# A change to a kernel

A Trainium2 kernel in raw Bass. Each change is traced through the code before it is run; then its result is given, and at the end why.

## The inputs

The reference program's inputs, by name, type and shape:

~~~text
x: float32 [256, 512]
src: int32 [4352]
dst: int32 [4352]
edge_weight: float32 [4352]
L0_gnn_W: float32 [512, 512]
L0_gnn_b: float32 [512]
L0_mix_W_qkv: float32 [512, 1536]
L0_mix_random_matrix: float32 [64, 32]
L0_mix_W_out: float32 [512, 512]
L0_mix_b_out: float32 [512]
L0_ffn_Wg: float32 [512, 8]
L0_ffn_bg: float32 [8]
L0_ffn_W1: float32 [8, 512, 64]
L0_ffn_b1: float32 [8, 64]
L0_ffn_W2: float32 [8, 64, 512]
L0_ffn_b2: float32 [8, 512]
L1_gnn_weight: float32 [512, 512]
L1_gnn_bias: float32 [512]
L1_mix_w_qkv: float32 [1536, 512]
L1_mix_b_qkv: float32 [1536]
L1_mix_w_proj: float32 [512, 512]
L1_mix_b_proj: float32 [512]
L1_mix_w_feat: float32 [256, 512]
L1_ffn_ln1_g: float32 [512]
L1_ffn_ln1_b: float32 [512]
L1_ffn_Wr: float32 [512, 64]
L1_ffn_codebook: float32 [64, 64]
L1_ffn_W1: float32 [64, 512, 64]
L1_ffn_b1: float32 [64, 64]
L1_ffn_W2: float32 [64, 64, 512]
L1_ffn_b2: float32 [64, 512]
L1_ffn_Ws1: float32 [512, 1024]
L1_ffn_bs1: float32 [1024]
L1_ffn_Ws2: float32 [1024, 512]
L1_ffn_bs2: float32 [512]
L1_ffn_ffln_g: float32 [512]
L1_ffn_ffln_b: float32 [512]
L1_ffn_Wf1: float32 [512, 64]
L1_ffn_bf1: float32 [64]
L1_ffn_Wf2: float32 [64, 512]
L1_ffn_bf2: float32 [512]
~~~

## The kernel

This version passes the check below. Parts that the changes do not touch are left out, as marked.

~~~python
from contextlib import ExitStack
import numpy as np
import concourse.bass as bass
from concourse import mybir
ALU = mybir.AluOpType
ACT = mybir.ActivationFunctionType
F32 = mybir.dt.float32
F32R = mybir.dt.float32r
F16 = mybir.dt.float16
I32 = mybir.dt.int32
U32 = mybir.dt.uint32
P = 128
T = 256
D = 512
NT = T // P
KT = D // P
EDGES = 4352
ET = EDGES // P
HEADS = 8
HD = D // HEADS
FD = HD // 2
E0 = 8
E1 = 64
DFF = 64
M1 = 256
SHARED_GROUPS = 2
GROUPS = SHARED_GROUPS + E1 * DFF // D
LN_EPS = 1e-5
NORM_EPS = 1e-6
DENOM_EPS = 1e-8
# ... lines 31 to 36 stand in the diff
SLOTS = 4
RAWS = 3
UNSPLIT = 2
V0, GNN0, OUT0, UP0, DOWN0, GNN1, K1, Q1, V1, PROJ1, FFN1 = range(11)
STATIC_AT = K1
def ffn1_blocks():
    order = [("up", 0)]
    for g in range(GROUPS):
        if g + 1 < GROUPS:
            order.append(("up", g + 1))
        order.append(("down", g))
    return order
FFN1_ORDER = ffn1_blocks()
BLOCKS = FFN1 + len(FFN1_ORDER)
# ... lines 51 to 57 left out
SM_R, SM_WG = 0, HD
SMALL = HD + KT * E0
ST_FEAT, ST_RF = 0, KT * M1
ROW_GNN0, ROW_OUT0 = 3, 4
ROW_GNN1, ROW_PROJ1, ROW_V1, ROW_SH, ROW_F2 = 0, 1, 2, 3, 4
NORMS = (("ln0", 2), ("z", 2), ("ln1", 2), ("ln2", 2), ("ln4", 2), ("ln3", 2), ("ln5", 2))
LN = (("ln0", 2), ("ln1", 2), ("ln2", 2), ("ln3", 2), ("ln5", 2))
CUTS = (("ln0", 2), ("fold", 4), ("q", 1), ("k", 1), ("v", 2), ("adj", 2), ("pr", 2), ("kv", 1), ("z", 2), ("ln1", 2),
        ("ln2", 2), ("sup", 2), ("k1", 2), ("q1", 2), ("kp", 1), ("v1", 2), ("qp", 1), ("kv1", 2), ("y1", 2),
        ("ln4", 2), ("ln5", 2))
SERIES = {
    "bn": LN, "mv": LN, "var": LN, "rstd": LN, "xn": NORMS,
    "turned": tuple(n for n in NORMS if n[0] != "ln3"), "hi": CUTS, "lo": CUTS, "affine": (("ln4", 4), ("ln5", 4)), "affine2": (("ln4", 4), ("ln5", 4)),
# ... lines 71 to 77 stand in the diff
    before = 0
    for other, times in SERIES.get(what, ()):
        if other == stage:
            return f"all_{what}", before
        before += times
    return name, 0
def nth(name, n):
    return series(name)[1] + n
def last_use(i):
    if i < FFN1:
        return (("v_done", 2), ("g_done", 2), ("o_done", 2), ("ffn0_up", 2),
                ("ffn0_out", 2), ("s_done", 2), ("k1_done", 2), ("q1_done", 2), ("v1_done", 2), ("p1_done", 2))[i]
    kind, g = FFN1_ORDER[i - FFN1]
    return f"ffn1_{kind}", 2 * g + 2
def gnn_kernel(nc, x, src, dst, ew, stream, cols, small, bg, rows0, rows1, codebook, b2_0, b2_1, wf2, out):
    with ExitStack() as ctx:
        def sb(name, shape, dt=F32):
            return ctx.enter_context(nc.sbuf_tensor(name, shape, dt))
        sems = {}
        def sem(name):
            name = series(name)[0]
            if name not in sems:
                sems[name] = ctx.enter_context(nc.semaphore(name))
            return sems[name]
        bank = [ctx.enter_context(nc.psum_tensor(f"bank{i}", [P, 512], F32)) for i in range(8)]
        raw = sb("raw", [P, RAWS, 2048])
        w_hi = [sb(f"w_hi{i}", [P, 2048], F32R) for i in range(SLOTS)]
        w_lo = [sb(f"w_lo{i}", [P, 2048], F32R) for i in range(SLOTS)]
        st_hi = sb("static_hi", [P, 2048], F32R)
        st_lo = sb("static_lo", [P, 2048], F32R)
        xs = sb("xs", [P, NT, D])
        base = sb("base", [P, NT, D])
# ... lines 110 to 117 stand in the diff
        wide_lo = sb("wide_lo", [P, 2048], F32R)
        qf_hi = sb("qf_hi", [P, 512], F32R)
        qf_lo = sb("qf_lo", [P, 512], F32R)
        kf_hi = sb("kf_hi", [P, 512], F32R)
        kf_lo = sb("kf_lo", [P, 512], F32R)
        fa = sb("fa", [P, 1024])
        fb = sb("fb", [P, 1024])
        adj_hi = sb("adj_hi", [P, 2, 512], F32R)
        adj_lo = sb("adj_lo", [P, 2, 512], F32R)
        sel = sb("sel", [P, E1 * DFF], F16)
        rows = sb("rows", [P, 5, D])
        colsb = sb("colsb", [P, COLS])
        smr = sb("small_raw", [P, SMALL])
        b2s = sb("b2s", [P, D])
        cbs = sb("cbs", [64, E1])
        bgs = sb("bgs", [P, E0])
        ident = sb("ident", [P, P])
        iota = sb("iota", [P, T])
        blockmask = sb("blockmask", [P, 256])
        edge_i = sb("edge_i", [P, 2, ET], I32)
        edge_f = sb("edge_f", [P, 2, ET])
# ... lines 139 to 145 stand in the diff
        warm = sb("warm", [P, 2])
        st = sb("bnst", [P, NT, 6])
        mv = sb("mv", [P, NT, 2])
        ve = sb("ve", [P, NT])
# ... lines 150 to 156 stand in the diff
        nrm = sb("nrm", [P, 2, 8])
        rden = sb("rden", [P, 2, 8])
        lg = sb("logits", [P, NT, E1])
        pe_ = sb("expl", [P, NT, E0])
        top = sb("top", [P, NT, 8])
        topi = sb("topi", [P, NT, 8], U32)
        topf = sb("topf", [P, NT, 8])
        wk = sb("wk", [P, NT, 8])
        comb = sb("comb", [P, NT, P])
        comb2 = xn[:, 1, 0:NT * P].rearrange("p (n e) -> p n e", n=NT)
        combT = blockmask
        combT16 = iota[:, 0:T // 2].bitcast(F16)
        rT = xn[0:64, 0, 0:T]
        iota2 = smr[:, 0:64].bitcast(F16)
        deg = sb("deg", [P, NT])
        degr = sb("degr", [P, NT])
        block = ctx.enter_context(nc.Block())
        hots = (adj_hi[:, :, :].rearrange("p a b -> p (a b)"), adj_lo[:, :, :].rearrange("p a b -> p (a b)"),
                pr_hi[:, :], pr_lo[:, :])
        def flat(t):
            return t[:, :, :].rearrange("p a b -> p (a b)")
# ... lines 178 to 186 stand in the diff
        def _(sp):
            sp.dma_start(edge_i[:, 0, :], src).then_inc(sem("src_in"), 16)
            for tt in range(NT):
                sp.dma_start(xs[:, tt, :], x[tt * P:(tt + 1) * P, :]).then_inc(sem(f"x{tt}_in"), 16)
            def load(r):
                if r >= RAWS + UNSPLIT:
                    sp.wait_ge(sem("raw_used"), r - RAWS - UNSPLIT + 1)
                elif r >= RAWS:
                    sp.wait_ge(sem("fold_done"), nth("fold_done", 2 * (r - RAWS) + 2))
                sp.dma_start(raw[:, r % RAWS, :], stream[r]).then_inc(sem(f"raw_in{r % RAWS}"), 16)
            sp.dma_start(smr[:, :], small).then_inc(sem("small_in"), 16)
            load(0)
            sp.dma_start(bgs[:, :], bg[0, :].partition_broadcast(P)).then_inc(sem("bg_in"), 16)
# ... lines 200 to 218 left out
        def _(pool):
# ... lines 220 to 233 left out
            pool.iota(blockmask[:, :], [[1, 4], [0, HD]], 0, 0,
# ... lines 235 to 238 left out
            for tt in range(NT):
                pool.wait_ge(sem(f"x{tt}_in"), 16)
                pool.tensor_tensor(base[:, tt, :], xs[:, tt, :], rows[:, ROW_OUT0, :],
                                   ALU.add).then_inc(sem("base0"), 1)
            for tt in range(NT):
                pool.wait_ge(sem("base0"), tt + 1)
                pool.tensor_tensor(base[:, tt, :], base[:, tt, :], rows[:, ROW_GNN0, :],
                                   ALU.add).then_inc(sem("base0"), 1)
            def base1():
                pool.wait_ge(sem("rows1_in"), 16)
                for n, row in enumerate((ROW_GNN1, ROW_PROJ1)):
                    for tt in range(NT):
# ... lines 251 to 254 left out
                        pool.tensor_tensor(base[:, tt, :], (base if n else xs)[:, tt, :], rows[:, row, :],
                                           ALU.add).then_inc(sem("base1"), 1)
            def base2():
                pool.wait_ge(sem("rows2_in"), 16)
                for tt in range(NT):
                    pool.wait_ge(sem("ln3_xn"), nth("ln3_xn", tt + 1))
                    pool.tensor_tensor(base[:, tt, :], xs[:, tt, :], fa[:, tt * D:(tt + 1) * D],
                                       ALU.add).then_inc(sem("base2"), 1)
                for tt in range(NT):
                    pool.wait_ge(sem("base2"), tt + 1)
                    pool.tensor_tensor(base[:, tt, :], base[:, tt, :], rows[:, ROW_F2, :],
                                       ALU.add).then_inc(sem("base2"), 1)
            def low(i):
                pool.wait_ge(sem("hi_cut"), i + 1)
                pool.tensor_tensor(w_lo[i % SLOTS][:, :], raw[:, raw_index(i) % RAWS, :],
                                   f32(w_hi[i % SLOTS][:, :]), ALU.subtract).then_inc(sem("raw_used"), 1)
            def low_static():
                pool.wait_ge(sem("static_hi_cut"), 1)
                pool.tensor_tensor(st_lo[:, :], raw[:, RAW_STATIC % RAWS, :], f32(st_hi[:, :]),
                                   ALU.subtract).then_inc(sem("raw_used"), 1)
            for i in range(BLOCKS):
# ... lines 276 to 293 left out
                low(i)
            rsqrt("ln5")
            for tt in range(NT):
                pool.wait_ge(sem("hmoe"), tt + 1)
                pool.wait_ge(sem("base2"), 4)
                pool.tensor_tensor(base[:, tt, :], base[:, tt, :], fa[:, tt * D:(tt + 1) * D],
                                   ALU.add).then_inc(sem("base3"), 1)
# ... lines 301 to 303 left out
        def _(pe):
            def mm3(o, a_hi, a_lo, b_hi, b_lo, first, last):
                pe.matmul(o, a_hi, b_hi, start=first, stop=False)
                pe.matmul(o, a_hi, b_lo, start=False, stop=False)
                return pe.matmul(o, a_lo, b_hi, start=False, stop=last)
# ... lines 309 to 329 left out
            def tokens_out(tag, banks, i, tt, kts=range(KT)):
                weights_ready(pe, i)
                for kt in kts:
                    a = slice(kt * T + tt * P, kt * T + (tt + 1) * P)
                    b = slice(kt * D, (kt + 1) * D)
                    ins = mm3(bank[banks[tt]][:, :], xT_hi[:, a], xT_lo[:, a], w_hi[i % SLOTS][:, b],
# ... lines 336 to 351 left out
            def fold(n, m):
                pe.wait_ge(sem("small_in"), 16)
                pe.wait_ge(sem(f"raw_in{n}"), 16)
                for kt in range(KT):
                    a = slice(kt * D + m * P, kt * D + (m + 1) * P)
                    o = bank[2 + 2 * n + m // 2][:, (m % 2) * T + kt * HD:(m % 2) * T + (kt + 1) * HD]
                    ins = pe.matmul(o, raw[:, n, a], smr[:, SM_R:SM_R + HD], start=True, stop=True)
                if m % 2 == 1:
                    ins.then_inc(sem("fold_done"), 1)
            def query(m):
                pe.wait_ge(sem("ln0_lo"), nth("ln0_lo", 2))
                pe.wait_ge(sem("fold_lo"), nth("fold_lo", 2))
                for kt in range(KT):
                    a = slice(kt * 512 + m * P, kt * 512 + (m + 1) * P)
                    b = slice(kt * T, (kt + 1) * T)
                    ins = mm3(bank[2][:, m * T:(m + 1) * T], wide_hi[:, a], wide_lo[:, a], xT_hi[:, b], xT_lo[:, b],
# ... lines 368 to 370 left out
            def key(tt):
                pe.wait_ge(sem("fold_lo"), nth("fold_lo", 4))
                for kt in range(KT):
                    a = slice(kt * T + tt * P, kt * T + (tt + 1) * P)
                    b = slice(kt * 512 + T, kt * 512 + 2 * T)
                    ins = mm3(bank[3][:, tt * T:(tt + 1) * T], xT_hi[:, a], xT_lo[:, a], wide_hi[:, b],
# ... lines 377 to 388 left out
            for j in range(ET):
                edges(j)
                if j in (TURN_AT, TURN_AT + 1):
                    turn("ln0", j - TURN_AT)
                if FOLD_AT <= j < FOLD_AT + 2 * KT:
                    fold((j - FOLD_AT) // KT, (j - FOLD_AT) % KT)
                if j in (QUERY_AT, QUERY_AT + 1):
                    query(j - QUERY_AT)
                if j in (KEY_AT, KEY_AT + 1):
                    key(j - KEY_AT)
                if VALUE_AT <= j < VALUE_AT + NT * KT:
                    tokens_out("v_done", (4, 5), V0, (j - VALUE_AT) // KT, ((j - VALUE_AT) % KT,))
                if GNN_AT <= j < GNN_AT + NT * KT:
                    tokens_out("g_done", (6, 7), GNN0, (j - GNN_AT) // KT, ((j - GNN_AT) % KT,))
            pe.wait_ge(sem("k_lo"), nth("k_lo", 1))
# ... lines 404 to 418 stand in the diff
                    a = slice(part * T + tt * P, part * T + (tt + 1) * P)
                    b = slice(h * D, (h + 1) * D)
                    ins = mm3(bank[tt][:, :], adj_hi[:, h, a], adj_lo[:, h, a], pr_hi[:, b], pr_lo[:, b],
                              h == 0, h == 1)
                ins.then_inc(sem(tag), 1)
            keep_clock(6, 4, w_hi[OUT0 % SLOTS][:, :])
            pe.wait_ge(sem("pr_lo"), nth("pr_lo", 2))
# ... lines 426 to 433 stand in the diff
                for m in range(2):
                    a = slice(m * T + tt * P, m * T + (tt + 1) * P)
                    ins = mm3(bank[3][:, 64 + 8 * tt + 4 * m:68 + 8 * tt + 4 * m], qf_hi[:, a], qf_lo[:, a],
                              ks_hi[:, m, :], ks_lo[:, m, :], True, True)
            ins.then_inc(sem("norms_done"), 1)
            for tt in range(NT):
                for m in range(2):
                    a = slice(m * T + tt * P, m * T + (tt + 1) * P)
                    b = slice(m * 256, (m + 1) * 256)
                    ins = mm3(bank[4 + tt][:, b], qf_hi[:, a], qf_lo[:, a], xT_hi[:, b], xT_lo[:, b], True, True)
                ins.then_inc(sem("z_done"), 1)
            weights_ready(pe, OUT0)
            for tt in range(NT):
                turn("z", tt)
            for tt in range(NT):
                tokens_after("o_done", bank[2 + tt][:, :], OUT0, tt, v_hi, v_lo, "z")
# ... lines 450 to 457 left out
            def up_part(tag, i, g, j, mm):
                for kt in range(KT):
                    a = slice(kt * D + (2 * j + mm) * P, kt * D + (2 * j + mm + 1) * P)
                    b = slice(kt * T, (kt + 1) * T)
                    ins = mm3(bank[2 + j][:, mm * T:(mm + 1) * T], w_hi[i % SLOTS][:, a],
# ... lines 463 to 476 left out
            def down_part(i, g, tt, m, first):
                a = slice((g % 2) * 1024 + m * T + tt * P, (g % 2) * 1024 + m * T + (tt + 1) * P)
                b = slice(m * D, (m + 1) * D)
                return mm3(bank[tt][:, :], wide_hi[:, a], wide_lo[:, a], w_hi[i % SLOTS][:, b],
# ... lines 481 to 502 left out
            for tt in range(NT):
                turn("ln1", tt)
                keep_clock(4, 0, adj_hi[:, 0, :])
                pe.wait_ge(sem("ln1_full"), tt + 1)
                for kt in range(KT):
                    a = slice(kt * T + tt * P, kt * T + (tt + 1) * P)
                    b = slice(SM_WG + kt * E0, SM_WG + (kt + 1) * E0)
                    ins = pe.matmul(bank[4][:, 8 + tt * 8:16 + tt * 8], fb[:, a], smr[:, b], start=(kt == 0),
# ... lines 511 to 530 left out
            def turned_out(tag, banks, i):
                weights_ready(pe, i)
                for m in range(KT):
                    for kt in range(KT):
                        a = slice(kt * D + m * P, kt * D + (m + 1) * P)
                        b = slice(kt * T, (kt + 1) * T)
                        ins = mm3(bank[banks[m // 2]][:, (m % 2) * T:(m % 2 + 1) * T], w_hi[i % SLOTS][:, a],
# ... lines 538 to 542 left out
            def features(n, name, b):
                pe.wait_ge(sem(f"{name}_lo"), nth(f"{name}_lo", 2))
                for tt in range(NT):
                    for kt in range(KT):
                        a = slice(n * 1024 + kt * T + tt * P, n * 1024 + kt * T + (tt + 1) * P)
                        f = slice(ST_FEAT + kt * M1, ST_FEAT + (kt + 1) * M1)
                        ins = mm3(bank[b][:, tt * M1:(tt + 1) * M1], wide_hi[:, a], wide_lo[:, a], st_hi[:, f],
                                  st_lo[:, f], kt == 0, kt == KT - 1)
                ins.then_inc(sem(f"{name}_feat"), 1)
            def norms(name, sq, c):
                pe.wait_ge(sem(f"{name}_sum"), 2)
                for tt in range(NT):
                    ins = pe.matmul(bank[7][:, c + tt:c + tt + 1], sq[:, tt * P:(tt + 1) * P], ones32[:, 0:1],
# ... lines 556 to 567 left out
            for tt in range(NT):
                pe.wait_ge(sem("qp"), tt + 1)
                for m in range(2):
                    ins = pe.transpose(bank[3][:, m * T + tt * P:m * T + (tt + 1) * P],
                                       fb[:, tt * M1 + m * P:tt * M1 + (m + 1) * P], ident[:, :])
            ins.then_inc(sem("qp_turned"), 1)
            pe.wait_ge(sem("q1_nb"), 1)
            pe.wait_ge(sem("kp_lo"), nth("kp_lo", 1))
            pe.wait_ge(sem("v1_lo"), nth("v1_lo", 2))
            for m in range(2):
                for tt in range(NT):
                    a = slice(tt * M1 + m * P, tt * M1 + (m + 1) * P)
                    b = slice(tt * D, (tt + 1) * D)
# ... lines 581 to 591 stand in the diff
            pe.wait_ge(sem("kv1_lo"), nth("kv1_lo", 2))
            for kt in range(KT):
                for m in range(2):
                    a = slice(m * D + kt * P, m * D + (kt + 1) * P)
                    b = slice(m * T, (m + 1) * T)
                    ins = mm3(bank[4 + kt // 2][:, (kt % 2) * T:(kt % 2 + 1) * T], xT_hi[:, a], xT_lo[:, a],
# ... lines 598 to 610 stand in the diff
                parts = [(v_hi[:, kt * T + tt * P:kt * T + (tt + 1) * P], v_lo[:, kt * T + tt * P:kt * T + (tt + 1) * P],
                          w_hi[PROJ1 % SLOTS][:, kt * D:(kt + 1) * D], w_lo[PROJ1 % SLOTS][:, kt * D:(kt + 1) * D])
                         for kt in range(KT)]
                grouped(bank[2 + tt][:, :], parts, "a", "y1_lo", 2).then_inc(sem("p1_done"), 1)
            def router_and_f(tag, b, t0, t1, split, n):
                pe.wait_ge(sem(f"{split}_hi"), nth(f"{split}_hi", n))
                parts = [(st_hi[:, ST_RF + kt * P:ST_RF + (kt + 1) * P], st_lo[:, ST_RF + kt * P:ST_RF + (kt + 1) * P],
                          xT_hi[:, kt * T + t0:kt * T + t1], xT_lo[:, kt * T + t0:kt * T + t1]) for kt in range(KT)]
                grouped(bank[b][:, t0:t1], parts, "b", f"{split}_lo", n).then_inc(sem(tag), 1)
            for tt in range(NT):
                turn("ln4", tt, True)
                keep_clock((10, 8)[tt], 0, st_hi[:, :])
            router_and_f("r_done", 4, 0, T, "ln4", 2)
# ... lines 624 to 656 left out
            for tt in range(NT):
                pe.wait_ge(sem("f1_silu"), tt + 1)
                pe.matmul(bank[6 + tt][:, :], fb[64:P, tt * P:(tt + 1) * P], b2s[64:P, :], start=True,
                          stop=True).then_inc(sem("f2_done"), 1)
        @block.scalar
        def _(act):
# ... lines 663 to 677 left out
            def high(tag, o, i, wait, n, scale=1.0):
                act.wait_ge(sem(wait), nth(wait, n))
                act.activation(o, i, ACT.Copy, scale=scale).then_inc(sem(f"{tag}_hi"), 1)
            def high_turned(tag, o, tt):
                high(tag, tile_of(o, tt), tile_of_bank(6 + tt), f"{tag}_turned", tt + 1)
            def affine_high(tag, g, b, tt):
                act.wait_ge(sem(f"{tag}_turned"), nth(f"{tag}_turned", tt + 1))
                for kt in range(KT // 2, KT):
                    act.activation(fb[:, kt * T + tt * P:kt * T + (tt + 1) * P],
# ... lines 687 to 689 left out
                high(tag, tile_of(xT_hi, tt), tile_of(fb, tt), f"{tag}_affine", 2 * tt + 2)
            def high_fold(n, h):
                high("fold", folded(wide_hi, n, h), bank[2 + 2 * n + h][:, :].rearrange("p (m c) -> p m c", m=2),
# ... lines 693 to 697 left out
            for j in range(ET):
# ... lines 699 to 702 left out
                if j in (4, 5):
                    high_turned("ln0", xT_hi, j - 4)
                if j in (8, 10, 12, 14):
                    high_fold((j - 8) // 4, (j - 8) // 2 % 2)
                if j in (9, 15, 21, 26):
                    high_block((9, 15, 21, 26).index(j))
                if j == 17:
                    elu_exp("q", fa[:, 0:512], fa[:, 512:1024])
                if j == 19:
                    high("q", qf_hi[:, :], fb[:, 0:512], "q_f", 1)
                if j == 20:
                    elu_exp("k", fb[:, 512:1024], xn[:, 0, :])
                if j == 22:
# ... lines 716 to 722 stand in the diff
                high("adj", adj_hi[:, h, :], bank[h][:, :], "hot_used", ET)
            for tt in range(NT):
                high("pr", pr_hi[:, tt * D:(tt + 1) * D], bank[6 + tt][:, :], "g_done", tt + 1)
            high("kv", xT_hi[:, 0:512], fb[:, 0:512], "kv_f", 2)
            high_block(5)
            high_static()
            for tt in range(NT):
                high_turned("z", v_hi, tt)
            for tt in range(NT):
                act.wait_ge(sem("ln1_turned"), nth("ln1_turned", tt + 1))
                act.activation(tile_of(fb, tt), tile_of_bank(6 + tt), ACT.Copy).then_inc(sem("ln1_full"), 1)
                high_turned("ln1", xT_hi, tt)
            for tt in range(NT):
# ... lines 736 to 755 left out
            for tt in range(NT):
                high("sup", pr_hi[:, tt * D:(tt + 1) * D], bank[tt][:, :], "s_done", tt + 1)
            for name, n, f, sq in (("k1", 0, fa, flat(xn)), ("q1", 1, fb, fa)):
                for h in range(2):
                    a = slice(h * 512, (h + 1) * 512)
                    high(name, wide_hi[:, n * 1024 + h * 512:n * 1024 + (h + 1) * 512], f[:, a], f"{name}_f",
# ... lines 762 to 770 left out
            for tt in range(NT):
                act.wait_ge(sem("k1_feat"), 1)
                act.activation(fb[:, 512 + tt * M1:512 + (tt + 1) * M1], bank[6][:, tt * M1:(tt + 1) * M1], ACT.Exp,
                               bias=nrm[:, 0, tt:tt + 1]).then_inc(sem("kp"), 1)
            high("kp", kf_hi[:, :], fb[:, 512:1024], "kp", 2, M1 ** -0.5)
# ... lines 776 to 778 left out
            for tt in range(NT):
                act.activation(fb[:, tt * M1:(tt + 1) * M1], bank[2][:, tt * M1:(tt + 1) * M1], ACT.Exp,
                               bias=nrm[:, 1, tt:tt + 1]).then_inc(sem("qp"), 1)
            for tt in range(NT):
                high("v1", v_hi[:, tt * D:(tt + 1) * D], xn[:, tt, :], "v1_f", tt + 1)
            high_block(12)
            high("qp", qf_hi[:, :], bank[3][:, :], "qp_turned", 1, M1 ** -0.5)
            for m in range(2):
                high("kv1", xT_hi[:, m * D:(m + 1) * D], bank[(6, 2)[m]][:, :], "kv1_done", m + 1)
            for h in range(2):
                high("y1", v_hi[:, h * 512:(h + 1) * 512], bank[4 + h][:, :], "y1_turned", h + 1)
# ... lines 790 to 807 left out
            for tt in range(NT):
                a = slice(tt * P, (tt + 1) * P)
                act.wait_ge(sem("f1_done"), tt + 1)
                act.activation(fb[64:P, a], bank[2 + tt][64:P, a], ACT.Silu,
                               bias=colsb[64:P, COL_BF1:COL_BF1 + 1]).then_inc(sem("f1_silu"), 1)
        @block.vector
        def _(dve):
            def stats(tag, tile, tt, event, n):
# ... lines 816 to 820 left out
                if tag == "ln3":
                    dve.tensor_scalar(ve2[:, tt:tt + 1], mv[:, tt, 1:2], 1.0 + LN_EPS, LN_EPS * LN_EPS, ALU.mult,
                                      ALU.add).then_inc(sem("normed_var"), 1)
                dve.tensor_scalar(ve[:, tt:tt + 1], mv[:, tt, 1:2], LN_EPS, None, ALU.add)\
                   .then_inc(sem(f"{tag}_var"), 1)
            def normalize(tag, tile, tt, out):
                dve.wait_ge(sem(f"{tag}_rstd"), nth(f"{tag}_rstd", tt + 1))
                dve.tensor_scalar(out, tile, mv[:, tt, 0:1], rstd[:, tt:tt + 1], ALU.subtract,
                                  ALU.mult).then_inc(sem(f"{tag}_xn"), 1)
            def low(tag, o, i, hi, n=1):
                dve.wait_ge(sem(f"{tag}_hi"), nth(f"{tag}_hi", n))
                dve.tensor_tensor(o, i, f32(hi), ALU.subtract).then_inc(sem(f"{tag}_lo"), 1)
            def low_turned(tag, lo, hi, tt):
                low(tag, tile_of(lo, tt), tile_of_bank(6 + tt), tile_of(hi, tt), tt + 1)
            x_tiles = [xs[:, tt, :] for tt in range(NT)]
            xn_tiles = [xn[:, tt, :] for tt in range(NT)]
# ... lines 837 to 843 stand in the diff
            dve.memset(pcol[64:P, 3:4], 1.0 / LO_SCALE).then_inc(sem("pcol_made"), 1)
            dve.wait_ge(sem("src_in"), 16)
            dve.wait_ge(sem("dst_in"), 16)
            dve.tensor_copy(edge_f[:, :, :], edge_i[:, :, :]).then_inc(sem("edges"), 1)
            dve.wait_ge(sem("ew_in"), 16)
            dve.tensor_copy(ew_hi[:, :], ewf[:, :]).then_inc(sem("ew_cut"), 1)
            dve.wait_ge(sem("ew_cut"), 1)
            dve.tensor_tensor(ew_lo[:, :], ewf[:, :], f32(ew_hi[:, :]), ALU.subtract).then_inc(sem("ew_cut"), 1)
            dve.wait_ge(sem("edges"), 1)
            dve.wait_ge(sem("ew_cut"), 2)
            dve.wait_ge(sem("iota_made"), 1)
            def low_fold(n, h):
                low("fold", folded(wide_lo, n, h), bank[2 + 2 * n + h][:, :].rearrange("p (m c) -> p m c", m=2),
                    folded(wide_hi, n, h), 2 * n + h + 1)
            for j in range(ET):
# ... lines 859 to 864 left out
                dve.tensor_scalar(hot[:, 3 * T:4 * T], iota[:, :], s, ew_lo[:, j:j + 1], ALU.is_equal,
                                  ALU.mult).then_inc(sem("hot"), 1)
# ... lines 867 to 877 left out
                if j == 18:
                    dve.wait_ge(sem("q_exp"), 1)
                    dve.scalar_tensor_tensor(out=fb[:, 0:512], in0=bank[2][:, :], scalar=0.0, in1=fa[:, 512:1024],
                                             op0=ALU.max, op1=ALU.add).then_inc(sem("q_f"), 1)
                if j == 19:
                    dve.wait_ge(sem("k_done"), nth("k_done", 1))
                    dve.tensor_scalar(fb[:, 512:1024], bank[3][:, :], 0.0, None, ALU.min).then_inc(sem("k_min"), 1)
                if j == 20:
                    low("q", qf_lo[:, :], fb[:, 0:512], qf_hi[:, :])
                if j == 21:
                    dve.wait_ge(sem("k_exp"), 1)
                    dve.scalar_tensor_tensor(out=xn[:, 1, :], in0=bank[3][:, :], scalar=0.0, in1=xn[:, 0, :],
                                             op0=ALU.max, op1=ALU.add).then_inc(sem("k_f"), 1)
                if j == 23:
# ... lines 892 to 898 stand in the diff
                    dve.tensor_scalar(blockmask[:, :], blockmask[:, :], pcol[:, 1:2], None,
                                      ALU.is_equal).then_inc(sem("blockmask"), 1)
                if j == 30:
                    dve.wait_ge(sem("pidx_made"), 1)
                    dve.tensor_copy(pcol[0:64, 2:3], pcol[0:64, 0:1])
                    dve.wait_ge(sem("experts_made"), 1)
                    dve.tensor_scalar(pcol[64:P, 2:3], pcol[64:P, 0:1], -64.0, None, ALU.add).then_inc(sem("pmod"), 1)
                    dve.wait_ge(sem("pmod"), 1)
                    dve.tensor_scalar(sel[:, :], sel[:, :], pcol[:, 2:3], pcol[:, 3:4], ALU.is_equal,
                                      ALU.mult).then_inc(sem("sel_made"), 1)
            for h in range(2):
                low("adj", adj_lo[:, h, :], bank[h][:, :], adj_hi[:, h, :], h + 1)
            for tt in range(NT):
                low("pr", pr_lo[:, tt * D:(tt + 1) * D], bank[6 + tt][:, :], pr_hi[:, tt * D:(tt + 1) * D], tt + 1)
            dve.wait_ge(sem("kv_done"), nth("kv_done", 1))
# ... lines 914 to 925 stand in the diff
            dve.wait_ge(sem("ks_hi"), nth("ks_hi", 1))
            dve.tensor_tensor(ks_lo[:, :, :], ksb[:, :, :], f32(ks_hi[:, :, :]), ALU.subtract)
            low("kv", xT_lo[:, 0:512], fb[:, 0:512], xT_hi[:, 0:512])
            dve.wait_ge(sem("k_lo"), nth("k_lo", 1))
            dve.wait_ge(sem("agg0_done"), nth("agg0_done", 2))
            dve.tensor_copy(deg[:, :], bank[7][:, 0:4:2]).then_inc(sem("deg"), 1)
            dve.wait_ge(sem("deg"), 1)
            dve.reciprocal(degr[:, :], deg[:, :]).then_inc(sem("degr"), 1)
            dve.wait_ge(sem("norms_done"), 1)
            dve.tensor_scalar(nrm[:, :, :], bank[3][:, 64:80].rearrange("p (t h) -> p t h", t=NT), NORM_EPS, None,
                              ALU.add).then_inc(sem("nrm"), 1)
            dve.wait_ge(sem("nrm"), 1)
            dve.reciprocal(rden[:, :, :], nrm[:, :, :]).then_inc(sem("rden"), 1)
            dve.wait_ge(sem("rden"), 1)
            for tt in range(NT):
                dve.wait_ge(sem("z_done"), nth("z_done", tt + 1))
                dve.tensor_tensor(xn[:, tt, :].rearrange("p (h f) -> p h f", h=HEADS),
                                  bank[4 + tt][:, :].rearrange("p (h f) -> p h f", h=HEADS),
                                  rden[:, tt, :].unsqueeze(2).to_broadcast([P, HEADS, HD]),
                                  ALU.mult).then_inc(sem("z_xn"), 1)
            for tt in range(NT):
                low_turned("z", v_lo, v_hi, tt)
            dve.wait_ge(sem("degr"), 1)
            for tt in range(NT):
                dve.wait_ge(sem("agg0_done"), nth("agg0_done", tt + 1))
                dve.wait_ge(sem("base0"), NT + tt + 1)
                dve.scalar_tensor_tensor(out=base[:, tt, :], in0=bank[tt][:, :], scalar=degr[:, tt:tt + 1],
                                         in1=base[:, tt, :], op0=ALU.mult, op1=ALU.add).then_inc(sem("mixed0"), 1)
            for tt in range(NT):
                dve.wait_ge(sem("o_done"), nth("o_done", tt + 1))
                dve.wait_ge(sem("mixed0"), tt + 1)
                dve.tensor_tensor(xs[:, tt, :], bank[2 + tt][:, :], base[:, tt, :], ALU.add).then_inc(sem("x1"), 1)
                stats("ln1", x_tiles[tt], tt, "x1", tt + 1)
                if tt == 1:
                    low("ln1", tile_of(xT_lo, 0), tile_of(fb, 0), tile_of(xT_hi, 0), 1)
                normalize("ln1", x_tiles[tt], tt, xn_tiles[tt])
            low("ln1", tile_of(xT_lo, 1), tile_of(fb, 1), tile_of(xT_hi, 1), 2)
            def select(n, tt, k):
# ... lines 964 to 966 left out
                dve.tensor_scalar(wk[:, tt, 0:1], top[:, tt, 0:1], -1.0, None, ALU.mult).then_inc(sem(f"negmax{n}"), 1)
# ... lines 968 to 970 left out
            def spread_halves(n, b):
                dve.wait_ge(sem(f"comb{n}_turned"), nth(f"comb{n}_turned", 1))
                dve.tensor_scalar(combT16[64:P, :], b[64:P, 0:T], LO_SCALE, None, ALU.mult)\
# ... lines 974 to 976 left out
                dve.scalar_tensor_tensor(out=combT16[64:P, :], in0=b[64:P, 0:T], scalar=LO_SCALE,
                                         in1=combT16[64:P, :], op0=ALU.mult, op1=ALU.subtract)\
# ... lines 979 to 982 left out
            dve.tensor_tensor(lg[:, :, 0:E0], bank[4][:, 8:24].rearrange("p (t e) -> p t e", t=NT),
                              bgs[:, :].unsqueeze(1).to_broadcast([P, NT, E0]), ALU.add).then_inc(sem("lg0"), 1)
# ... lines 985 to 988 left out
            for tt in range(NT):
                dve.wait_ge(sem("sum0"), tt + 1)
                dve.reciprocal(wk[:, tt, 2:3], wk[:, tt, 1:2]).then_inc(sem("score0"), 1)
                dve.wait_ge(sem("score0"), tt + 1)
                dve.wait_ge(sem("topf0"), tt + 1)
                dve.tensor_scalar(comb[:, tt, :], iota2[:, :], topf[:, tt, 0:1], wk[:, tt, 2:3], ALU.is_equal,
                                  ALU.mult).then_inc(sem("comb0"), 1)
            spread_halves(0, bank[5])
            def hidden(tag, g, routed):
                for j in range(2):
# ... lines 999 to 1003 left out
                    if routed:
                        n = g - (SHARED_GROUPS if tag == "ffn1" else 0)
                        dve.wait_ge(sem(f"{tag}_spread"), nth(f"{tag}_spread", 2 * n + j + 1))
                        dve.tensor_tensor(fb[:, a], fa[:, a], bank[6 + j][:, :], ALU.mult)\
                           .then_inc(sem(f"{tag}_scaled"), 1)
                    else:
                        dve.tensor_scalar(fb[:, a], fa[:, a], SHARED_SCALE, None, ALU.mult)\
# ... lines 1011 to 1014 left out
                    dve.tensor_copy(wide_hi[:, o], fb[:, a]).then_inc(sem(f"{tag}_act_hi"), 1)
                    dve.wait_ge(sem(f"{tag}_act_hi"), nth(f"{tag}_act_hi", 2 * g + j + 1))
                    dve.tensor_tensor(wide_lo[:, o], fb[:, a], f32(wide_hi[:, o]), ALU.subtract)\
                       .then_inc(sem(f"{tag}_act_lo"), 1)
            hidden("ffn0", 0, True)
            for tt in range(NT):
                dve.wait_ge(sem("ffn0_out"), tt + 1)
                dve.tensor_tensor(xs[:, tt, :], bank[tt][:, :], xs[:, tt, :], ALU.add).then_inc(sem("x2"), 1)
# ... lines 1023 to 1027 left out
            for tt in range(NT):
                low("sup", pr_lo[:, tt * D:(tt + 1) * D], bank[tt][:, :], pr_hi[:, tt * D:(tt + 1) * D], tt + 1)
            dve.wait_ge(sem("cols_in"), 16)
            def negative_norms(n, name):
                dve.wait_ge(sem(f"{name}_norm"), 1)
                dve.tensor_scalar(nrm[:, n, 0:2], bank[7][:, 8 * n:8 * n + 2], -0.5, None,
                                  ALU.mult).then_inc(sem(f"{name}_nb"), 1)
            for name, n, f, sq, col in (("k1", 0, fa, flat(xn), COL_BK), ("q1", 1, fb, fa, COL_BQ)):
                for h in range(2):
                    dve.wait_ge(sem(f"{name}_done"), nth(f"{name}_done", h + 1))
                    for mm in range(2):
                        m = 2 * h + mm
                        dve.tensor_scalar(f[:, m * T:(m + 1) * T], bank[2 + 2 * n + h][:, mm * T:(mm + 1) * T],
                                          colsb[:, col + m:col + m + 1], None, ALU.add).then_inc(sem(f"{name}_f"), 1)
                for h in range(2):
                    a = slice(h * 512, (h + 1) * 512)
                    o = slice(n * 1024 + h * 512, n * 1024 + (h + 1) * 512)
                    low(name, wide_lo[:, o], f[:, a], wide_hi[:, o], h + 1)
                dve.wait_ge(sem(f"{name}_sq"), 2)
                dve.tensor_tensor(sq[:, 0:512], sq[:, 0:512], sq[:, 512:1024], ALU.add).then_inc(sem(f"{name}_sum"), 1)
                dve.wait_ge(sem(f"{name}_sum"), 1)
                dve.tensor_tensor(sq[:, 0:T], sq[:, 0:T], sq[:, T:2 * T], ALU.add).then_inc(sem(f"{name}_sum"), 1)
# ... lines 1050 to 1052 left out
            def low_scaled(tag, lo, i, hi):
                dve.wait_ge(sem(f"{tag}_hi"), nth(f"{tag}_hi", 1))
                dve.scalar_tensor_tensor(out=lo, in0=i, scalar=M1 ** -0.5, in1=f32(hi), op0=ALU.mult,
                                         op1=ALU.subtract).then_inc(sem(f"{tag}_lo"), 1)
            low_scaled("kp", kf_lo[:, :], fb[:, 512:1024], kf_hi[:, :])
            dve.wait_ge(sem("rows1_in"), 16)
            for tt in range(NT):
                dve.wait_ge(sem("v1_done"), nth("v1_done", tt + 1))
                dve.tensor_tensor(xn[:, tt, :], bank[4 + tt][:, :], rows[:, ROW_V1, :], ALU.add)\
                   .then_inc(sem("v1_f"), 1)
            for tt in range(NT):
                a = slice(tt * D, (tt + 1) * D)
                low("v1", v_lo[:, a], xn[:, tt, :], v_hi[:, a], tt + 1)
            low_scaled("qp", qf_lo[:, :], bank[3][:, :], qf_hi[:, :])
            for m in range(2):
# ... lines 1068 to 1084 stand in the diff
                dve.tensor_tensor(base[:, tt, :], bank[tt][:, :], base[:, tt, :], ALU.add).then_inc(sem("mixed1"), 1)
            dve.wait_ge(sem("denr1"), 1)
            def affine(tag, g, b, tt):
                dve.wait_ge(sem(f"{tag}_turned"), nth(f"{tag}_turned", tt + 1))
                for kt in range(KT // 2):
                    dve.tensor_scalar(fb[:, kt * T + tt * P:kt * T + (tt + 1) * P],
                                      bank[6 + tt][:, kt * P:(kt + 1) * P], colsb[:, g + kt:g + kt + 1],
                                      colsb[:, b + kt:b + kt + 1], ALU.mult, ALU.add).then_inc(sem(f"{tag}_affine"), 1)
            for tt in range(NT):
                dve.wait_ge(sem("p1_done"), nth("p1_done", tt + 1))
                dve.wait_ge(sem("mixed1"), tt + 1)
                dve.scalar_tensor_tensor(out=xs[:, tt, :], in0=bank[2 + tt][:, :], scalar=degr[:, tt:tt + 1],
                                         in1=base[:, tt, :], op0=ALU.mult, op1=ALU.add).then_inc(sem("x3"), 1)
                stats("ln3", x_tiles[tt], tt, "x3", tt + 1)
# ... lines 1099 to 1101 left out
                dve.tensor_scalar(xn[:, tt, :], xs[:, tt, :], mv[:, tt, 0:1], rstd2[:, tt:tt + 1], ALU.subtract,
                                  ALU.mult).then_inc(sem("ln4_xn"), 1)
            affine("ln4", COL_LN_G, COL_LN_B, 1)
            for tt in range(NT):
                low("ln4", tile_of(xT_lo, tt), tile_of(fb, tt), tile_of(xT_hi, tt), tt + 1)
# ... lines 1107 to 1109 left out
            dve.tensor_scalar(lg[:, :, :], bank[5][:, 0:NT * E1].rearrange("p (t e) -> p t e", t=NT), 1.0 / TEMP,
                              None, ALU.mult).then_inc(sem("lg1"), 1)
            dve.wait_ge(sem("lg1"), 1)
            for tt in range(NT):
                select(1, tt, 2)
            for tt in range(NT):
                dve.wait_ge(sem("sum1"), tt + 1)
                dve.reciprocal(wk[:, tt, 4:5], wk[:, tt, 1:2]).then_inc(sem("score1"), 1)
                dve.wait_ge(sem("score1"), tt + 1)
                dve.tensor_scalar(wk[:, tt, 5:7], wk[:, tt, 2:4], wk[:, tt, 4:5], None, ALU.mult)\
# ... lines 1120 to 1122 left out
                for k, c in enumerate((comb, comb2)):
                    dve.tensor_scalar(c[:, tt, :], iota2[:, :], topf[:, tt, k:k + 1], wk[:, tt, 5 + k:6 + k],
                                      ALU.is_equal, ALU.mult).then_inc(sem("picked"), 1)
                dve.wait_ge(sem("picked"), 2 * tt + 2)
                dve.tensor_tensor(comb[:, tt, :], comb[:, tt, :], comb2[:, tt, :], ALU.add).then_inc(sem("comb1"), 1)
# ... lines 1128 to 1132 left out
            for tt in range(NT):
                dve.wait_ge(sem("ffn1_out"), tt + 1)
                dve.scalar_tensor_tensor(out=fa_tiles[tt], in0=rows[:, ROW_SH, :], scalar=SHARED_SCALE,
                                         in1=bank[tt][:, :], op0=ALU.mult, op1=ALU.add).then_inc(sem("hmoe"), 1)
# ... lines 1137 to 1140 left out
            low("ln5", tile_of(xT_lo, 0), tile_of(fb, 0), tile_of(xT_hi, 0), 1)
            affine("ln5", COL_FF_G, COL_FF_B, 1)
            low("ln5", tile_of(xT_lo, 1), tile_of(fb, 1), tile_of(xT_hi, 1), 2)
            for tt in range(NT):
                dve.wait_ge(sem("f2_done"), tt + 1)
                dve.wait_ge(sem("base3"), tt + 1)
                dve.tensor_tensor(xs[:, tt, :], bank[6 + tt][:, :], base[:, tt, :], ALU.add).then_inc(sem("y_done"), 1)
def blocks_of(m):
    return m.reshape(KT, P, -1).transpose(1, 0, 2).reshape(P, -1)
def kernel(**inputs):
# ... lines 1151 to 1172 left out
    for at, v in ((COL_B1_0, w["L0_ffn_b1"]), (COL_LN_G, w["L1_ffn_ln1_g"]), (COL_LN_B, w["L1_ffn_ln1_b"]),
# ... lines 1174 to 1176 left out
        cols[:, at:at + v.shape[1]] = v
    cols[64:P, COL_BF1] = w["L1_ffn_bf1"]
    small = np.zeros((P, SMALL), np.float32)
    small[0:HD, 0:FD] = small[HD:P, FD:HD] = w["L0_mix_random_matrix"]
# ... lines 1181 to 1199 left out
~~~

## The check

Each version is built for the chip and then run in the instruction-level simulator with its race detector on. The run must end, and the outputs must be finite and agree with the reference within bounds. A version can fail by a data race, a semaphore race, a deadlock, NaN or inf, wrong values, a read of memory that it has not written, or a refusal by the build. The simulator fills memory that was never written with NaN and refuses most reads of bytes that still belong to an earlier tile.

## Change 1, to the kernel above

~~~diff
--- before.py
+++ after.py
@@ -31,6 +31,7 @@
 TEMP = 0.7
 SHARED_SCALE = 0.25
 LO_SCALE = 4096.0
+VW = D // 2 + 2
 HOTS = 4
 TURN_AT, FOLD_AT, QUERY_AT, KEY_AT, VALUE_AT = 1, 3, 12, 15, 17
 GNN_AT = VALUE_AT + NT * KT
@@ -71,7 +72,7 @@
     "f": (("q", 1), ("k", 1), ("kv", 2), ("k1", 4), ("q1", 4), ("v1", 2)),
     "done": (("fold", 4), ("q", 1), ("k", 1), ("v", 2), ("g", 2), ("kv", 1), ("agg0", 2), ("z", 2), ("o", 2),
              ("lg0", 1), ("s", 2), ("k1", 2), ("q1", 2), ("v1", 2), ("kv1", 2),
-             ("ksum1", 1), ("den1", 1), ("p1", 2), ("r", 1), ("lg1", 1)),
+             ("ksum1", 1), ("p1", 2), ("r", 1), ("lg1", 1)),
 }
 def series(name):
     stage, _, what = name.rpartition("_")
@@ -110,8 +111,8 @@
         xn = sb("xn", [P, NT, D])
         xT_hi = sb("xT_hi", [P, 1024], F32R)
         xT_lo = sb("xT_lo", [P, 1024], F32R)
-        v_hi = sb("v_hi", [P, 1024], F32R)
-        v_lo = sb("v_lo", [P, 1024], F32R)
+        v_hi = sb("v_hi", [P, NT * 2 * VW], F32R)
+        v_lo = sb("v_lo", [P, NT * 2 * VW], F32R)
         pr_hi = sb("proj_hi", [P, 1024], F32R)
         pr_lo = sb("proj_lo", [P, 1024], F32R)
         wide_hi = sb("wide_hi", [P, 2048], F32R)
@@ -139,7 +140,7 @@
         ewf = sb("ewf", [P, ET])
         ew_hi = sb("ew_hi", [P, ET], F32R)
         ew_lo = sb("ew_lo", [P, ET])
-        ones = sb("ones", [P, 2], F32R)
+        ones = sb("ones", [P, P], F32R)
         ones32 = sb("ones32", [P, 2])
         pcol = sb("pcol", [P, 4])
         mhalf = sb("mhalf", [P, 2])
@@ -150,7 +151,6 @@
         rstd = sb("rstd", [P, NT])
         ve2 = sb("ve2", [P, NT])
         rstd2 = sb("rstd2", [P, NT])
-        ks = sb("ks", [P, 2])
         ksb = sb("ksb", [P, 2, 4])
         ks_hi = sb("ks_hi", [P, 2, 4], F32R)
         ks_lo = sb("ks_lo", [P, 2, 4], F32R)
@@ -178,9 +178,13 @@
         def f32(ap):
             return ap.bitcast(F32)
         def tile_of(t, tt):
-            return t[:, :].rearrange("p (k t) -> p k t", k=KT)[:, :, tt * P:(tt + 1) * P]
+            return t[:, 0:KT * T].rearrange("p (k t) -> p k t", k=KT)[:, :, tt * P:(tt + 1) * P]
         def tile_of_bank(b):
             return bank[b][:, :].rearrange("p (k t) -> p k t", k=KT)
+        def values(t, tt, at=0, to=D // 2):
+            return t[:, 2 * tt * VW:2 * (tt + 1) * VW].rearrange("p (m c) -> p m c", m=2)[:, :, at:to]
+        def halves(b):
+            return b[:, :].rearrange("p (m c) -> p m c", m=2)
         def folded(t, n, h):
             return t[:, :].rearrange("p (m c) -> p m c", m=KT)[:, 2 * h:2 * h + 2, n * T:(n + 1) * T]
         @block.sync
@@ -404,15 +408,13 @@
             pe.wait_ge(sem("q_lo"), nth("q_lo", 1))
             pe.wait_ge(sem("v_lo"), nth("v_lo", 2))
             pe.wait_ge(sem("ones_made"), 1)
+            pe.wait_ge(sem("value_ones"), NT)
             for m in range(2):
                 for tt in range(NT):
                     a = slice(tt * T + m * P, tt * T + (m + 1) * P)
-                    b = slice(tt * D + m * 256, tt * D + (m + 1) * 256)
-                    mm3(bank[2][:, m * 256:(m + 1) * 256], kf_hi[:, a], kf_lo[:, a], v_hi[:, b], v_lo[:, b],
-                        tt == 0, tt == NT - 1)
-                    pe.matmul(bank[3][:, 2 * m:2 * m + 2], kf_hi[:, a], ones[:, :], start=(tt == 0), stop=False)
-                    ins = pe.matmul(bank[3][:, 2 * m:2 * m + 2], kf_lo[:, a], ones[:, :], start=False,
-                                    stop=(tt == NT - 1))
+                    b = slice((2 * tt + m) * VW, (2 * tt + m + 1) * VW)
+                    ins = mm3(bank[2 + m][:, 0:VW], kf_hi[:, a], kf_lo[:, a], v_hi[:, b], v_lo[:, b],
+                              tt == 0, tt == NT - 1)
             ins.then_inc(sem("kv_done"), 1)
             def aggregate(tag, part, tt):
                 for h in range(2):
@@ -426,8 +428,8 @@
             for tt in range(NT):
                 for h in range(2):
                     a = slice(tt * P, (tt + 1) * P)
-                    pe.matmul(bank[7][:, 2 * tt:2 * tt + 2], adj_hi[:, h, a], ones[:, :], start=(h == 0), stop=False)
-                    pe.matmul(bank[7][:, 2 * tt:2 * tt + 2], adj_lo[:, h, a], ones[:, :], start=False, stop=(h == 1))
+                    pe.matmul(bank[7][:, 2 * tt:2 * tt + 2], adj_hi[:, h, a], ones[:, 0:2], start=(h == 0), stop=False)
+                    pe.matmul(bank[7][:, 2 * tt:2 * tt + 2], adj_lo[:, h, a], ones[:, 0:2], start=False, stop=(h == 1))
                 aggregate("agg0_done", 0, tt)
             pe.wait_ge(sem("kv_lo"), nth("kv_lo", 1))
             for tt in range(NT):
@@ -581,11 +583,10 @@
                     ins = mm3(bank[(6, 2)[m]][:, :], kf_hi[:, a], kf_lo[:, a], v_hi[:, b], v_lo[:, b], tt == 0,
                               tt == NT - 1)
                 ins.then_inc(sem("kv1_done"), 1)
-                for tt in range(NT):
-                    a = slice(tt * M1 + m * P, tt * M1 + (m + 1) * P)
-                    pe.matmul(bank[7][:, 16 + 2 * m:18 + 2 * m], kf_hi[:, a], ones[:, :], start=(tt == 0), stop=False)
-                    ins = pe.matmul(bank[7][:, 16 + 2 * m:18 + 2 * m], kf_lo[:, a], ones[:, :], start=False,
-                                    stop=(tt == NT - 1))
+            for tt in range(NT):
+                a = slice(tt * M1, (tt + 1) * M1)
+                pe.matmul(bank[7][:, 0:M1], ones[:, :], kf_hi[:, a], start=(tt == 0), stop=False)
+                ins = pe.matmul(bank[7][:, 0:M1], ones[:, :], kf_lo[:, a], start=False, stop=(tt == NT - 1))
             ins.then_inc(sem("ksum1_done"), 1)
             aggregate("agg1_done", 1, 1)
             pe.wait_ge(sem("qp_lo"), nth("qp_lo", 1))
@@ -598,13 +599,6 @@
                               qf_hi[:, b], qf_lo[:, b], m == 0, m == 1)
                 if kt % 2 == 1:
                     ins.then_inc(sem("y1_turned"), 1)
-            pe.wait_ge(sem("ks1_lo"), nth("ks1_lo", 1))
-            for tt in range(NT):
-                for m in range(2):
-                    a = slice(m * T + tt * P, m * T + (tt + 1) * P)
-                    ins = mm3(bank[7][:, 24 + 2 * tt:26 + 2 * tt], qf_hi[:, a], qf_lo[:, a], ks_hi[:, m, 0:2],
-                              ks_lo[:, m, 0:2], m == 0, m == 1)
-            ins.then_inc(sem("den1_done"), 1)
             weights_ready(pe, PROJ1)
             pe.wait_ge(sem("y1_hi"), nth("y1_hi", 2))
             for tt in range(NT):
@@ -716,7 +710,7 @@
                     high("k", kf_hi[:, :], xn[:, 1, :], "k_f", 1)
                 if j in (24, 28):
                     tt = (j - 24) // 4
-                    high("v", v_hi[:, tt * D:(tt + 1) * D], bank[4 + tt][:, :], "v_done", tt + 1)
+                    high("v", values(v_hi, tt), halves(bank[4 + tt]), "v_done", tt + 1)
                 if j == 30:
                     high_block(4)
             for h in range(2):
@@ -837,7 +831,11 @@
             fa_tiles = [fa[:, tt * D:(tt + 1) * D] for tt in range(NT)]
             dve.memset(ones32[:, :], 1.0).then_inc(sem("ones32_made"), 1)
             dve.wait_ge(sem("ones32_made"), 1)
-            dve.tensor_copy(ones[:, :], ones32[:, :]).then_inc(sem("ones_made"), 1)
+            dve.tensor_copy(ones[:, :], ones32[:, 0:1].to_broadcast([P, P])).then_inc(sem("ones_made"), 1)
+            for tt in range(NT):
+                dve.tensor_copy(values(v_hi, tt, D // 2, VW), ones32[:, 0:1].unsqueeze(2).to_broadcast([P, 2, 2]))
+                dve.tensor_scalar(values(v_lo, tt, D // 2, VW), ones32[:, 0:1].unsqueeze(2).to_broadcast([P, 2, 2]),
+                                  0.0, None, ALU.mult).then_inc(sem("value_ones"), 1)
             for q in range(4):
                 dve.memset(pcol[32 * q:32 * q + 32, 1:2], float(q))
             dve.memset(pcol[0:64, 3:4], 1.0)
@@ -892,7 +890,7 @@
                     low("k", kf_lo[:, :], xn[:, 1, :], kf_hi[:, :])
                 if j in (25, 29):
                     tt = (j - 25) // 4
-                    low("v", v_lo[:, tt * D:(tt + 1) * D], bank[4 + tt][:, :], v_hi[:, tt * D:(tt + 1) * D], tt + 1)
+                    low("v", values(v_lo, tt), halves(bank[4 + tt]), values(v_hi, tt), tt + 1)
                 if j == 26:
                     dve.wait_ge(sem("heads_made"), 1)
                     dve.wait_ge(sem("pcol_made"), 1)
@@ -914,12 +912,10 @@
             dve.wait_ge(sem("blockmask"), 1)
             dve.wait_ge(sem("q_lo"), nth("q_lo", 1))
             for m in range(2):
-                dve.tensor_tensor(fb[:, m * 256:(m + 1) * 256], bank[2][:, m * 256:(m + 1) * 256], blockmask[:, :],
+                dve.tensor_tensor(fb[:, m * 256:(m + 1) * 256], bank[2 + m][:, 0:256], blockmask[:, :],
                                   ALU.mult).then_inc(sem("kv_f"), 1)
-            dve.tensor_copy(ks[:, :], bank[3][:, 0:4:2]).then_inc(sem("ks"), 1)
-            dve.wait_ge(sem("ks"), 1)
             for m in range(2):
-                dve.tensor_scalar(ksb[:, m, :], blockmask[:, 0:256:HD], ks[:, m:m + 1], None,
+                dve.tensor_tensor(ksb[:, m, :], blockmask[:, 0:256:HD], bank[2 + m][:, 256:257].to_broadcast([P, 4]),
                                   ALU.mult).then_inc(sem("ksb"), 1)
             dve.wait_ge(sem("ksb"), 2)
             dve.tensor_copy(ks_hi[:, :, :], ksb[:, :, :]).then_inc(sem("ks_hi"), 1)
@@ -1068,17 +1064,15 @@
                 a = slice(m * D, (m + 1) * D)
                 low("kv1", xT_lo[:, a], bank[(6, 2)[m]][:, :], xT_hi[:, a], m + 1)
             dve.wait_ge(sem("ksum1_done"), nth("ksum1_done", 1))
-            sums = bank[7][:, 16:20].rearrange("p (m c) -> p m c", m=2)
-            dve.tensor_copy(ks_hi[:, :, 0:2], sums).then_inc(sem("ks1_hi"), 1)
-            dve.wait_ge(sem("ks1_hi"), nth("ks1_hi", 1))
-            dve.tensor_tensor(ks_lo[:, :, 0:2], sums, f32(ks_hi[:, :, 0:2]), ALU.subtract).then_inc(sem("ks1_lo"), 1)
+            for tt in range(NT):
+                q = fb[:, tt * M1:(tt + 1) * M1]
+                dve.tensor_tensor_reduce(q, q, bank[7][:, 0:M1], M1 ** -0.5, DENOM_EPS, ALU.mult, ALU.add,
+                                         deg[:, tt:tt + 1]).then_inc(sem("den1"), 1)
+            dve.wait_ge(sem("den1"), 2)
+            dve.reciprocal(degr[:, :], deg[:, :]).then_inc(sem("denr1"), 1)
             for h in range(2):
                 a = slice(h * 512, (h + 1) * 512)
                 low("y1", v_lo[:, a], bank[4 + h][:, :], v_hi[:, a], h + 1)
-            dve.wait_ge(sem("den1_done"), nth("den1_done", 1))
-            dve.tensor_scalar(deg[:, :], bank[7][:, 24:28:2], DENOM_EPS, None, ALU.add).then_inc(sem("den1"), 1)
-            dve.wait_ge(sem("den1"), 1)
-            dve.reciprocal(degr[:, :], deg[:, :]).then_inc(sem("denr1"), 1)
             for tt in range(NT):
                 dve.wait_ge(sem("agg1_done"), nth("agg1_done", tt + 1))
                 dve.wait_ge(sem("base1"), 4)
~~~

### Trace

1. Hunks in order.
- `VW = D // 2 + 2` = 258.
- The "done" series loses `("den1", 1)`.
- `v_hi`, `v_lo` grow from 1024 to 1032 columns; `ones` goes from [P,2] to [P,P]; `ks` goes away.
- `tile_of` is limited to `0:KT*T`; `values` and `halves` are new.
- PE kv: outputs move to banks 2 and 3, columns 0:258, with a wait on `value_ones`.
- Degree matmuls take `ones[:, 0:2]`.
- PE ksum1: `ones` stationary, output in bank 7 columns 0:256.
- PE den1 matmuls and the `ks1_lo` wait are removed.
- ACT `high("v")` and DVE `low("v")` write through `values`.
- DVE start: `ones` broadcast, value columns, `value_ones`.
- DVE kv: reads banks 2 and 3; `ksb` becomes a `tensor_tensor`.
- DVE den1: two `tensor_tensor_reduce` in place on `fb`, into `deg`.

2. Series counts. `series` computes offsets from the table, so p1, r and lg1 shift down by one. The matching increment `ins.then_inc(sem("den1_done"), 1)` and wait `dve.wait_ge(sem("den1_done"), ...)` both go. In the printed PE order kv1 gives two, ksum1 one, then p1 two, which is the table order. `ks1_hi` and `ks1_lo` are not in CUTS, and all their printed uses vanish together.

3. Space. Bytes per partition: w 65536, raw 24576, static 16384, xs/base/xn 12288, xT and pr 16384, v 8256, wide 16384, qf/kf 8192, fa/fb 8192, adj 8192, sel 8192, rows 10240, small 384, b2s 2048, cbs 256, bgs 32, ident 512, iota and blockmask 2048, edges 544. The sum is 208640. The ew buffers add 408, ones 512, ones32/pcol/mhalf 32, warm/st/mv/ve 80, rstd trio 24, ksb trio 96, nrm/rden 128, lg 512, pe_ 64, the top group 256, comb 1024, deg/degr 16. Total 211792, plus `colsb`. The Trainium skill's SBUF page gives about 208 KiB usable, so about 1,200 bytes remain for `COLS` (under 300 columns). `COLS` is left out; growth is only 560 bytes. A refusal here is possible but unlikely.

4. Are the new value columns written before PE reads them? For tt=0, `values(v_hi, 0, 256, 258)` covers columns 256:258 and 514:516; for tt=1, 772:774 and 1030:1032. The source `ones32[:, 0:1].unsqueeze(2)` is [P,1,1], broadcast to [P,2,2], matching the output. `ones32` is ready through `dve.wait_ge(sem("ones32_made"), 1)`. `v_lo` gets 1·0 = 0. The v_hi copy has no increment, but the following `tensor_scalar` does; the queue is strict FIFO, and the VectorE page has the next operation start only when the pipe has emptied. PE waits for `value_ones` at NT = 2, so all four are written.

5. Do the data columns line up? ACT writes `values(v_hi, tt)` as [P,2,256] from `halves(bank[4+tt])`. For (tt=1, m=0), b = 516:774; data are 516:772 and ones 772:774. For (1,1), b = 774:1032. Every byte of every slice is written, and the ACT columns are disjoint from the ones. `v_lo` uses the same map, after `v_hi`.

6. kv accumulation. For m=0, bank 2 gets start at tt=0 and stop at tt=1; m=1 does the same in bank 3. Each group has its own bank, so neither start flag clears the other group's bits. Width is 258 fp32, below 512. Column 256 becomes kf_hi·1 + kf_hi·0 + kf_lo·1, the key sum as before. Old bank 2 and 3 contents, q and k, are read by DVE before `q_lo` and `k_lo`; PE waits for both. The single `kv_done` on the last matmul covers m=0 because matmuls complete in order.

7. Bank 3 now carries wide data, and the norms write columns 64:80 of it. Could they overwrite kv before it is read? PE first executes `pe.wait_ge(sem("kv_lo"), ...)`. DVE gives that increment after the `kv_f` products and after both `ksb` operations, so every reader of bank 3 has finished.

8. `ksb` operands: `blockmask[:, 0:256:HD]` is [P,4] in SBUF, `bank[2 + m][:, 256:257].to_broadcast([P, 4])` is one PSUM input. At most one tensor input from PSUM is allowed, and this has one. The value per head equals the former scalar product. `ksb` 2 is still awaited before `ks_hi`.

9. Reuse of `v_hi`: z turns write through `tile_of`, columns 0:1024, after z is transposed, which PE issues behind kv. The ones below column 1024 are lost then, but v1 reads dense slices `tt*D:(tt+1)*D`, written dense by ACT and DVE. No printed later read reaches 1024:1032.

10. Other users of `ones`: the two degree matmuls now slice 0:2, and `norms` uses `ones32`. Uses in left-out lines cannot be seen.

11. ksum1 in bank 7: stationary [128,128], moving `kf_hi[:, 0:256]` then `[:, 256:512]`, output [128,256]. Each output row is the sum over tokens, the same on all partitions. Start is set only on the first hi matmul, the three others add. Earlier residents of columns 0:2 and 8:10 are the norms; their DVE reads precede `q1_nb`, which PE awaits. k1_nb comes earlier on DVE. The bits cleared belong to no open group.

12. Could a PE write to bank 7 collide with the DVE reads in `tensor_tensor_reduce`? After `ksum1_done`, PE goes to bank 1, banks 4 and 5, banks 2 and 3. The next printed bank 7 write is `turn("ln4", ...)` for tt=1, which depends on `ln4_xn`, issued by DVE long after. ACT reads no bank 7 in between.

13. In-place write of `fb[:, 0:512]`. Its readers are PE's qp transposes. DVE already passed `low_scaled("qp", ...)`, which waits for `qp_hi`; ACT gave that after `qp_turned`, so the transposes are done, and ACT's exps precede it too. The half 512:1024 is untouched. The next `fb` writers are the ln4 affines, behind DVE work.

14. Value: fb holds unscaled exp(q) with tokens on partitions; kf is scaled by M1^-0.5; the operation's scale supplies q's factor, and DENOM_EPS seeds the sum. This equals the old denominator. The argument order and the seed reading of `tensor_tensor_reduce` are not documented in the Trainium skill; that is the main uncertainty. `deg` column tt is written, `den1` 2 awaited, then `reciprocal`. `deg` and `degr` had only DVE readers in layer 0.

15. Removed `ks1_lo` wait: did it protect p1's banks? Bank 2 is drained by `kv1_lo` 2, bank 3 by `qp_lo`; both waits remain. No cycle appears: DVE needs only `ksum1_done`, which PE gives before waiting for `qp_lo` and `kv1_lo`.

16. Weighing: no fault follows from the printed lines. The riskiest new access is the in-place reduce on `fb` against PE's transposes, closed by `high("qp", ..., "qp_turned", ...)` and the DVE wait for `qp_hi`. Remaining risks are the reduce's builder semantics, then the unseen `COLS`. The forecast is that the version should pass.

Verdict before the run: it passes the check (chance of passing: 84 in 100).

### Result

The version passed the check.

## Why change 1 passed

A near version failed with a data race:

~~~text
RaceCondition: Single-core race (core 0)
WRITE(v_hi) without proper synchronization with prior op READ(v_hi) which is PE instruction #360, but this WRITE is only synchronized with PE instructions through #354.
Prior Instruction I-754 :  PE Matmult out=[dt.float32@bank2_set:[[512, 128], [1, 512]]] in=[dt.float32r@w_lo2_set+1024:[[2048, 128], [1, 512]], dt.float32r@v_hi_set+512:[[1032, 128], [1, 128]]] start_tensor_calc=False stop_tensor_calc=False tile_size=(128, 128) tile_position=(0, 0) 
[cut]
~~~

From that version to this one:

~~~diff
--- before.py
+++ after.py
@@ -179,5 +179,5 @@
             return ap.bitcast(F32)
         def tile_of(t, tt):
-            return t[:, :].rearrange("p (k t) -> p k t", k=KT)[:, :, tt * P:(tt + 1) * P]
+            return t[:, 0:KT * T].rearrange("p (k t) -> p k t", k=KT)[:, :, tt * P:(tt + 1) * P]
         def tile_of_bank(b):
             return bank[b][:, :].rearrange("p (k t) -> p k t", k=KT)
~~~

Widening `v_hi` and `v_lo` to `NT * 2 * VW` = 1032 columns could most easily have broken `tile_of`, which lays z, four blocks deep, over the same buffers. `t[:, 0:KT * T]` keeps 1024 columns and a block step of 256, matching the output projection's `kt * T + tt * P`.

The near version used `t[:, :]`. Since 1032 divides by four, it builds, but with step 258. Token tile 1, block 1 then covers 386:514 instead of 384:512. The message's read is `v_hi` 512:640 with `w_lo2_set+1024` into bank 2: the `OUT0` product for kt = 2, tt = 0. The two overlap in columns 512 and 513. The likely write is ACT's `high_turned("z", v_hi, tt)` for tt = 1, but the cut message does not name it. With step 256, token tiles 0 and 1 are disjoint, so that read needs no order against that write. The 1024-wide kernel had the same separation through `t[:, :]`.

Step 258 would also have put z blocks off the columns that the projection reads.

The deciding rule comes from the code: the view's step must equal the reader's. The missing order comes from the message. The four ones slots, 256:258, 514:516, 772:774 and 1030:1032, are awaited through `value_ones`.

The trace in hindsight. The forecast was right. No single step decided it; step 9 came nearest. It wrote "through `tile_of`, columns 0:1024" but never compared the block step, 256 against 258, with the projection's slices, so the main risk was noted without being tested. Step 4 is false in "the next operation start only when the pipe has emptied": the VectorE page says that an operation that is not held starts earlier, and that the drain is no data-visibility fence. The simulator reported nothing about the `v_hi` copy that carries no increment. The space sum recounts to 211792. Step 3 rested on the unseen `COLS` and step 14 on a guess at `tensor_tensor_reduce`; the pass settles both for this build and simulator.

To carry over. When a buffer that is also seen through a `rearrange` over its full width gets padding columns, recompute the view's block step and compare it with the slices its readers use; a width that still divides evenly raises no build error.
